# A change to a kernel

A Trainium2 kernel in raw Bass. Each change is traced through the code before it is run; then its result is given, and at the end why.

## The inputs

From the reference program:

~~~python
kernel_name = 'mk_seq_preln_d1_jaxref_r4_16c52b'
_drawn_inputs = setup_inputs
def setup_inputs(seed: int=0):
    np.random.seed(seed)
    _w = jnp.asarray
    def _L0_attn_setup():
        import jax, jax.numpy as jnp
        import numpy as np
        B, N, D = (2, 512, 256)
        H, DH = (16, 64)
        SOFTCLAMP = 50.0
        SCALE = DH ** (-0.5)
        key = jax.random.key(seed)
        ks = jax.random.split(key, 5)
        std = D ** (-0.5)
        return {'x': jax.random.normal(ks[0], (B, N, D), dtype=jnp.float32), 'Wq': jax.random.normal(ks[1], (H * DH, D), dtype=jnp.float32) * std, 'Wk': jax.random.normal(ks[2], (H * DH, D), dtype=jnp.float32) * std, 'Wv': jax.random.normal(ks[3], (H * DH, D), dtype=jnp.float32) * std, 'Wo': jax.random.normal(ks[4], (D, H * DH), dtype=jnp.float32) * std}
    _L0_attn_in = _L0_attn_setup()
    def _L0_ffn_setup():
        import jax, jax.numpy as jnp
        import numpy as np
        D, FF, E, K = (256, 256, 8, 2)
        B, S = (4, 256)
        def _gelu(x):
            return jax.nn.gelu(x, approximate=False)
        key = jax.random.key(seed)
        ks = jax.random.split(key, 12)
        s = 0.02
        return {'x': jax.random.normal(ks[0], (B, S, D), jnp.float32), 'gate_w': jax.random.normal(ks[1], (D, E), jnp.float32) * s, 'gate_b': jnp.zeros((E,), jnp.float32), 'sw1': jax.random.normal(ks[2], (D, FF), jnp.float32) * s, 'sb1': jnp.zeros((FF,), jnp.float32), 'sw2': jax.random.normal(ks[3], (FF, D), jnp.float32) * s, 'sb2': jnp.zeros((D,), jnp.float32), 'w1': jax.random.normal(ks[4], (E, D, FF), jnp.float32) * s, 'b1': jnp.zeros((E, FF), jnp.float32), 'w2': jax.random.normal(ks[5], (E, FF, D), jnp.float32) * s, 'b2': jnp.zeros((E, D), jnp.float32)}
    _L0_ffn_in = _L0_ffn_setup()
    _d = {'L0_attn_x': _L0_attn_in['x'], 'L0_attn_Wq': _L0_attn_in['Wq'], 'L0_attn_Wk': _L0_attn_in['Wk'], 'L0_attn_Wv': _L0_attn_in['Wv'], 'L0_attn_Wo': _L0_attn_in['Wo'], 'L0_ffn_gate_w': _L0_ffn_in['gate_w'], 'L0_ffn_gate_b': _L0_ffn_in['gate_b'], 'L0_ffn_sw1': _L0_ffn_in['sw1'], 'L0_ffn_sb1': _L0_ffn_in['sb1'], 'L0_ffn_sw2': _L0_ffn_in['sw2'], 'L0_ffn_sb2': _L0_ffn_in['sb2'], 'L0_ffn_w1': _L0_ffn_in['w1'], 'L0_ffn_b1': _L0_ffn_in['b1'], 'L0_ffn_w2': _L0_ffn_in['w2'], 'L0_ffn_b2': _L0_ffn_in['b2']}
    _x0 = _d['L0_attn_x']
    _d['L0_attn_x'] = jax.random.normal(jax.random.fold_in(jax.random.key(seed), 1), (16, 512, 256), dtype=_x0.dtype)
    del _x0
    return _d
def setup_inputs(seed=0):
    import zlib
    import numpy as np
    out = dict(_drawn_inputs(seed))
    spreads = {'L0_ffn_gate_b': (0.0, 0.521),
     'L0_ffn_sb1': (0.0, 0.536),
     'L0_ffn_sb2': (0.0, 0.1),
     'L0_ffn_b1': (0.0, 0.8),
     'L0_ffn_b2': (0.0, 0.332)}
    factors = {'L0_ffn_w1': 4.301, 'L0_ffn_w2': 4.011}
    for name, (base, spread) in spreads.items():
        noise = np.random.default_rng([zlib.crc32(name.encode()), seed]).standard_normal(out[name].shape)
        drawn = base * np.exp(spread * noise) if base else spread * noise
        out[name] = jnp.asarray(drawn.astype(out[name].dtype))
    for name, factor in factors.items():
        out[name] = (out[name] * factor).astype(out[name].dtype)
    return out
~~~

## The kernel

This version passes the check below. Parts that the changes do not touch are left out, as marked.

~~~python
from contextlib import ExitStack
import concourse.bass as bass
from concourse import mybir
F32 = mybir.dt.float32
F32R = mybir.dt.float32r
I32 = mybir.dt.int32
ALU = mybir.AluOpType
ACT = mybir.ActivationFunctionType
AX = mybir.AxisListType
P = 128
D = 256
DC = D // P
NSEQ, N = 16, 512
NT = N // P
TOKENS = NSEQ * N
H, DH = 16, 64
PAIRS = H // 2
QUAD = 4
QD = P // QUAD
PROBS = 4
HD = H * DH
FF = 256
FC = FF // P
E = 8
K = 2
# ... lines 26 to 34 left out
IDLE_ROW = E * REGION
ROWS = IDLE_ROW + P
GOES_TO, WEIGHT = (D + 3, 0), (D + 2, 1)
TOKEN, BASE = 2, D + 4
FIRST, SECOND = slice(TOKEN, BASE + D), slice(0, TOKEN + D)
# ... lines 40 to 46 stand in the diff
        return [("scores", i, p, u) for u in UNIT_ORDER]
    units = [("turn1", 0, 0, 0), ("qk", 0, 0, 0)]
    for i in range(NSEQ):
        for p in range(PAIRS):
# ... lines 51 to 71 left out
AT = {unit: n for n, unit in enumerate(RING)}
EMPTIED_BY_ACT = ("scores", "v", "hidden")
EMPTIED = []
for unit in RING:
# ... lines 76 to 82 stand in the diff
    with ExitStack() as ctx:
        def sb(name, shape, dt=F32, stack=ctx):
            return stack.enter_context(nc.sbuf_tensor(name, shape, dt))
        def ps(name, shape):
            return ctx.enter_context(nc.psum_tensor(name, shape, F32))
        def sem(name):
            return ctx.enter_context(nc.semaphore(name))
# ... lines 90 to 92 left out
        with ExitStack() as arena:
            w_e1 = [sb(f"w_e1{s}", [P, DC, E * FF], F32R, arena) for s in ("h", "l")]
            w_e2 = [sb(f"w_e2{s}", [P, FC, E * D], F32R, arena) for s in ("h", "l")]
# ... lines 96 to 110 left out
        w_1 = [w[:, GATE:].rearrange("p (c f) -> p c f", c=DC) for w in split["w_1"]]
        w_2 = [w[:, :].rearrange("p (c d) -> p c d", c=FC) for w in split["w_2"]]
        sb2_rows = sb("sb2_rows", [P, D], F32R)
        b1s = sb("b1s", [P, FC])
        gate_b = sb("gate_b", [E, 1])
# ... lines 116 to 122 stand in the diff
        tile_no = sb("tile_no", [P, 1])
        region = sb("region", [P, K, E])
        weights_at = sb("weights_at", [P, K, E])
        with ExitStack() as under:
            gelu = sb("gelu", [P, FC, N], F32, under)
        x2T = [sb(f"x2T{s}", [P, DC, N], F32R) for s in ("h", "l")]
        hT = [x2T[1], x2T[0]]
        row = sb("row", [P, NT, ROW])
        gateT = sb("gateT", [E, N])
# ... lines 132 to 139 stand in the diff
            for name in ("var_eps", "minus_half", "rstd", "newton"):
                ln[k][name] = sb(f"{name}{k}", [P, NT, 1])
        logit = sb("logit", [P, NT, E])
        norm1 = sb("norm1", [P, NT, 1])
# ... lines 144 to 147 left out
        chosen = sb("chosen", [P, K, NT, E], F32R)
        place = sb("place", [P, K, NT, E])
        taken = sb("taken", [P, K, NT + 1, E])
        totals_of = sb("totals_of", [P, K, NT, E])
# ... lines 152 to 157 stand in the diff
        mine = sb("mine", [P, K, E])
        found = sb("found", [P, 3, K, E])
        looked_up = sb("looked_up", [P, 3, K, 1])
        table_cols = sb("table_cols", [P, 2, K])
        table = sb("table", [2 * K, P], I32)
        pad_at = sb("pad_at", [P, K, E], I32)
        with ExitStack() as arena:
# ... lines 165 to 171 left out
            probs = [[sb(f"prob{k}{u}", [P, 2, UNIT_COLS[u]], F32, arena) for u in range(3)]
                     for k in reversed(range(PROBS))][::-1]
            key_sum = [sb(f"key_sum{k}", [P, 2, N - P], F32, arena) for k in range(2)]
            norm = sb("norm", [P, N], F32, arena)
            qT = sb("qT", [P, 2, N], F32R, arena)
# ... lines 177 to 187 stand in the diff
        acc = ps("acc", [P, 2, N])
        bank_o = ps("bank_o", [P, N])
        bank_d = ps("bank_d", [P, N])
        acc_tiles = acc[:, :, :].rearrange("p b (t d) -> p b t d", d=D)
# ... lines 192 to 212 left out
        zeroed = sem("zeroed")
# ... lines 214 to 228 left out
        e_hi = sem("e_hi")
        e_lo = sem("e_lo")
        bias_split = sem("bias_split")
        bias_placed = sem("bias_placed")
# ... lines 233 to 236 left out
        table_turned = sem("table_turned")
# ... lines 238 to 241 left out
        table_ready = sem("table_ready")
        padded = sem("padded")
        xin_loaded = [sem(f"xin_loaded{k}") for k in range(XIN)]
        base_loaded = [sem(f"base_loaded{k}") for k in range(XIN)]
        turned = sem("turned")
        in_hi = sem("in_hi")
# ... lines 248 to 254 stand in the diff
        y_ready = sem("y_ready")
        sent = [sem(f"sent{k}") for k in range(YOUT)]
        def rows(a):
            return a.rearrange("(c p) f -> p c f", p=P)
# ... lines 259 to 270 left out
        parts = [("w_k", 0), ("w_q", 1), ("w_o", 3), ("w_1", 5), ("w_2", 6)]
        x_tiles = x.rearrange("s (t p) d -> s p t d", p=P)
        out_rows = out.rearrange("s n d -> (s n) d")
# ... lines 274 to 279 stand in the diff
        @block.sync
        def _(sp):
            sp.dma_start(x_next[:, :, :], x_tiles[0]).then_inc(xnext_loaded, 16)
            for k, (dst, src) in enumerate(loads):
                sp.dma_start(dst, src).then_inc(loaded[k], 16)
                if k == 3:
# ... lines 286 to 291 stand in the diff
            sp.dma_start(base[IDLE_ROW:ROWS, :], pad[:, BASE:]).then_inc(idle_padded, 16)
# ... lines 293 to 303 stand in the diff
                    sp.dma_start(x_next[:, :, :], x_tiles[i + 1]).then_inc(xnext_loaded, 16)
                if i >= 1:
                    sp.wait_ge(residual_added, i)
                sp.dma_start(x_res[:, :, :], x_tiles[i]).then_inc(xres_loaded, 16)
            def load_experts(k, dst, src):
# ... lines 309 to 311 left out
            def rows_from(where, cells):
                return nc.values_load_multi_w_load_instructions(
                    where, engines=(mybir.EngineType.SP,), min_val=0, max_val=IDLE_ROW,
                    skip_runtime_bounds_check_because="counts of at most 8192 tokens in a region, or the idle block")[1]
            sp.wait_ge(ring_full, AT["qk", NSEQ - 1, PAIRS - 1, 0] + 1)
            load_experts(0, raw_e1, w1)
            sp.wait_ge(projected, NSEQ * PAIRS)
            load_experts(1, raw_e2, w2)
            sp.wait_ge(pad_known, 1)
            sp.wait_ge(pad_ready, 4)
            pad_rows = rows_from(pad_at[0:1, :, :].rearrange("p k e -> p (k e)"), K * E)
            for e in range(E):
                sp.dma_start(first[bass.ds(pad_rows[e], P), :], pad[:, FIRST]).then_inc(padded, 16)
            sp.wait_ge(first_sent, NSEQ * NT * 16)
            sp.wait_ge(padded, 16 * E)
            sp.wait_ge(idle_padded, 16 * 3)
            sp.wait_ge(table_ready, 1)
            def load_base(n):
                sp.dma_start(xin[n % XIN][:, BASE:],
                             base[bass.ds(tile_rows[n], P), :]).then_inc(base_loaded[n % XIN], 16)
            LAG = 2
            tile_rows = {}
            for n, (k, j) in enumerate(TILE):
                if j % BATCH == 0:
                    loaded_rows = rows_from(table[k:k + 1, j:j + BATCH], BATCH)
                    tile_rows.update({n + m: row for m, row in enumerate(loaded_rows) if j + m < TILES})
                if n == XIN:
                    for e in range(E):
                        row = pad_rows[E + e]
                        sp.dma_start(second[bass.ds(row, P), :], pad[:, SECOND]).then_inc(later_padded, 16)
                        sp.dma_start(base[bass.ds(row, P), :], pad[:, BASE:]).then_inc(later_padded, 16)
                if n == TILES:
                    sp.wait_ge(second_sent, NSEQ * NT * 16)
                    sp.wait_ge(later_padded, 16 * 2 * E)
                if n >= XIN:
                    sp.wait_ge(sent[(n - XIN) % YOUT], 16 * ((n - XIN) // YOUT + 1))
                at = xin[n % XIN]
                if k == 0:
                    sp.dma_start(at[:, FIRST], first[bass.ds(tile_rows[n], P), :]).then_inc(xin_loaded[n % XIN], 16)
                else:
                    sp.dma_start(at[:, SECOND],
                                 second[bass.ds(tile_rows[n], P), :]).then_inc(xin_loaded[n % XIN], 16)
                if n == TILES + LAG:
                    for m in range(YOUT):
                        sp.wait_ge(sent[m], 16 * len([t for t in range(TILES) if t % YOUT == m]))
# ... lines 357 to 360 left out
            for m in range(YOUT):
                sp.wait_ge(sent[m], 16 * len([t for t in range(len(TILE)) if t % YOUT == m]))
        @block.gpsimd
        def _(pool):
# ... lines 365 to 367 left out
            def clear_pad():
                nc.gpsimd.memset(pad[:, :], 0.0).then_inc(pad_ready, 1)
# ... lines 370 to 377 left out
            nc.gpsimd.memset(sb2_rows[:, :].bitcast(F32), 0.0).then_inc(const_ready, 1)
# ... lines 379 to 388 left out
            nc.gpsimd.iota(region[:, :, :], [[0, K], [REGION, E]], base=0, channel_multiplier=0,
                           allow_small_or_imprecise_dtypes=True)
            nc.gpsimd.iota(weights_at[:, :, :], [[0, K], [D, E]], base=0, channel_multiplier=0,
                           allow_small_or_imprecise_dtypes=True)
# ... lines 393 to 404 stand in the diff
                pool.wait_ge(x2n_ready, i + 1)
                pool.wait_ge(slot_steps, (i + 1) * SLOT_STEPS)
                for t in range(NT):
                    nc.gpsimd.indirect_dma_start(
                        out=second[:, :], out_offset=bass.IndirectOffsetOnAxis(ap=slot_ids[:, 1, t:t + 1], axis=0),
# ... lines 410 to 429 left out
            def sum_keys(i, p):
# ... lines 431 to 436 left out
                nc.gpsimd.tensor_tensor(sums[:, :, :], t0[:, :, P:N], t13[:, :, 0:N - P],
                                        ALU.add).then_inc(sum_steps, 1)
                pool.wait_ge(sum_steps, 3 * g + 1)
                nc.gpsimd.tensor_tensor(sums[:, :, P:], sums[:, :, P:], t2[:, :, :],
                                        ALU.add).then_inc(sum_steps, 1)
                pool.wait_ge(sum_steps, 3 * g + 2)
                nc.gpsimd.tensor_tensor(sums[:, :, 2 * P:], sums[:, :, 2 * P:],
                                        t13[:, :, N - P:], ALU.add).then_inc(sum_steps, 1)
# ... lines 445 to 447 left out
            nc.gpsimd.tensor_tensor(split["w_v"][1][:, :], raw["w_v"][:, :], split["w_v"][0][:, :].bitcast(F32),
                                    ALU.subtract).then_inc(v_split, 1)
# ... lines 450 to 467 left out
            for n, (k, j) in enumerate(TILE):
                pool.wait_ge(y_ready, n + 1)
                goes = xin[n % XIN][:, GOES_TO[k]:GOES_TO[k] + 1].bitcast(I32)
                if k == 0:
                    nc.gpsimd.indirect_dma_start(
                        out=base[:, :], out_offset=bass.IndirectOffsetOnAxis(ap=goes, axis=0),
                        in_=y_out[n % YOUT][:, :], in_offset=None, bounds_check=IDLE_ROW - 1,
                        oob_is_err=False).then_inc(sent[n % YOUT], 16)
                else:
                    nc.gpsimd.indirect_dma_start(
                        out=out_rows, out_offset=bass.IndirectOffsetOnAxis(ap=goes, axis=0),
                        in_=y_out[n % YOUT][:, :], in_offset=None, bounds_check=TOKENS - 1,
                        oob_is_err=False).then_inc(sent[n % YOUT], 16)
        @block.scalar
        def _(act):
            def split_hi(k):
# ... lines 484 to 487 left out
                nc.scalar.copy(split[name][0][:, :], raw[name][:, :]).then_inc(hi_split, 1)
# ... lines 489 to 492 left out
            def copy_xn_hi(i):
                slot = filled("turn1", i, 0, 0)
                nc.scalar.copy(xnT[0][:, :, :], slot[:, :, :]).then_inc(xn_hi, 1)
            def copy_v(i, t):
                slot = filled("v", i, t, 0)
                nc.scalar.copy(v[:, t, :], slot[:, :, :].rearrange("p a n -> p (a n)")).then_inc(act_emptied, 1)
# ... lines 499 to 523 left out
            def copy_x2_hi(i):
                slot = filled("turn2", i, 0, 0)
                nc.scalar.copy(x2T[0][:, :, :], slot[:, :, :]).then_inc(x2_hi, 1)
# ... lines 527 to 535 left out
            def split_experts(part):
                src = (raw_e1, raw_e2)[part]
                dst = (w_e1, w_e2)[part][0]
                act.wait_ge(experts_loaded[part], 16 * DC)
                for c in range(DC):
                    for half in (slice(0, E * FF // 2), slice(E * FF // 2, E * FF)):
                        nc.scalar.copy(dst[:, c, half], src[:, c, half]).then_inc(e_hi, 1)
# ... lines 543 to 579 left out
            split_experts(0)
            copy_x2_hi(NSEQ - 1)
            act.wait_ge(projected, NSEQ * PAIRS)
# ... lines 583 to 616 stand in the diff
                name, _ = parts[k]
                dve.wait_ge(hi_split, k + 1)
                nc.vector.tensor_tensor(split[name][1][:, :], raw[name][:, :],
                                        split[name][0][:, :].bitcast(F32), ALU.subtract).then_inc(lo_split, 1)
# ... lines 621 to 630 left out
            def layernorm_guess(which, i):
# ... lines 632 to 639 left out
                nc.vector.tensor_scalar(b["minus_half"][:, :, :], variance, EPS, -0.5, ALU.add,
                                        ALU.mult).then_inc(done, 1)
                dve.wait_ge(done, steps + 3)
                nc.vector.tensor_scalar(b["rstd"][:, :, :].bitcast(I32), b["var_eps"][:, :, :].bitcast(I32), -0.5,
                                        RSQRT_GUESS, ALU.mult, ALU.add).then_inc(done, 1)
            def layernorm_newton(which, i):
                b, steps, done = ln[which], i * LN_STEPS, ln_steps[which]
                rstd, newton = b["rstd"][:, :, :], b["newton"][:, :, :]
                for k in range(NEWTON):
                    dve.wait_ge(done, steps + (4 + 3 * k))
                    nc.vector.tensor_tensor(newton, rstd, rstd, ALU.mult).then_inc(done, 1)
                    dve.wait_ge(done, steps + (5 + 3 * k))
                    nc.vector.tensor_tensor(newton, newton, b["minus_half"][:, :, :], ALU.mult).then_inc(done, 1)
                    dve.wait_ge(done, steps + (6 + 3 * k))
                    nc.vector.scalar_tensor_tensor(rstd, newton, 1.5, rstd, ALU.add, ALU.mult).then_inc(done, 1)
# ... lines 655 to 661 left out
            def empty_turned1(i):
                slot = ring[AT["turn1", i, 0, 0] % 2]
                dve.wait_ge(xn_hi, i + 1)
                nc.vector.tensor_tensor(xnT[1][:, :, :], slot[:, :, :], xnT[0][:, :, :].bitcast(F32),
                                        ALU.subtract).then_inc(dve_emptied, 1)
            def empty_turned2(i):
                slot = ring[AT["turn2", i, 0, 0] % 2]
                dve.wait_ge(x2_hi, i + 1)
                nc.vector.tensor_tensor(x2T[1][:, :, :], slot[:, :, :], x2T[0][:, :, :].bitcast(F32),
                                        ALU.subtract).then_inc(dve_emptied, 1)
# ... lines 672 to 683 left out
            def weigh_values(i, c):
                g, quad = i * PAIRS + c, (i * PAIRS + c) // 2
                if c % 2 == 0:
# ... lines 687 to 689 left out
                    nc.vector.reciprocal(norm[:, :], bank_d[:, :]).then_inc(inverted, 1)
# ... lines 691 to 694 left out
                nc.vector.tensor_tensor(weighed[:, :], bank_o[:, :], norm[:, :], ALU.mult).then_inc(o_steps, 1)
            def split_values(i, c):
# ... lines 697 to 702 left out
                nc.vector.tensor_tensor(oT[1][:, :], weighed[:, :], oT[0][:, :].bitcast(F32),
                                        ALU.subtract).then_inc(o_steps, 1)
# ... lines 705 to 720 left out
            def empty_gate(i):
                n = AT["gate", i, 0, 0]
                dve.wait_ge(ring_full, n + 1)
                nc.vector.tensor_scalar(gateT[:, :], ring[n % 2][0:E, 0, :], gate_b[:, :], None,
                                        ALU.add).then_inc(dve_emptied, 1)
            def split_hidden(i):
# ... lines 727 to 729 left out
                nc.vector.tensor_tensor(hT[1][:, :, :], gelu[:, :, :], hT[0][:, :, :].bitcast(F32),
                                        ALU.subtract).then_inc(h_steps, 1)
            GATE_STEPS = 8
            def empty_logits(i):
# ... lines 734 to 738 left out
                nc.vector.tensor_tensor(logit[:, :, :], gates, norm1[:, :, :].to_broadcast([P, NT, E]),
                                        ALU.subtract).then_inc(dve_emptied, 1)
            def choose(i):
                step = [1]
                def then(ins):
                    step[0] += 1
                    ins.then_inc(gate_steps, 1)
                    dve.wait_ge(gate_steps, i * GATE_STEPS + step[0])
# ... lines 747 to 751 left out
                shape = [P, NT, E, E]
# ... lines 753 to 773 left out
            def place_tokens(i):
                step = [0]
                def then(ins):
                    step[0] += 1
                    ins.then_inc(slot_steps, 1)
                    dve.wait_ge(slot_steps, i * SLOT_STEPS + step[0])
# ... lines 780 to 814 left out
            for k in range(2):
                split_lo_part(k, slice(0, P)).then_inc(lo_first, 1)
            empty_turned1(0)
            empty_qk(0, 0)
            for k in range(2):
                split_lo_part(k, slice(P, HD)).then_inc(lo_split, 1)
            dve.wait_ge(small_loaded, 16 * 3)
            nc.vector.tensor_copy(bias_part[0][:, :], bias_raw[:, :]).then_inc(bias_split, 1)
            dve.wait_ge(bias_split, 1)
            nc.vector.tensor_tensor(bias_part[1][:, :], bias_raw[:, :], bias_part[0][:, :].bitcast(F32),
                                    ALU.subtract).then_inc(bias_split, 1)
# ... lines 826 to 900 left out
            def then(ins):
                step[0] += 1
                ins.then_inc(table_steps, 1)
                dve.wait_ge(table_steps, step[0])
            waiting = taken[:, :, 0, :]
            then(nc.vector.tensor_tensor(tiles_of[:, :, :], waiting, region[:, :, :], ALU.subtract))
            then(nc.vector.tensor_scalar(tiles_of[:, :, :], tiles_of[:, :, :], 1.0 / P,
                                         (P - 1.0) / P - 0.5 + 0.5 / P, ALU.mult, ALU.add))
# ... lines 909 to 916 stand in the diff
            then(nc.vector.tensor_scalar(found[:, 2, :, :], starts[:, :, :], tile_no[:, :], None, ALU.is_le))
            nc.vector.tensor_scalar(starts[:, :, :], starts[:, :, :], -float(P), -float(IDLE_ROW), ALU.mult,
                                    ALU.add)
            then(nc.vector.tensor_tensor(found[:, 2, :, :], found[:, 2, :, :], mine[:, :, :], ALU.subtract))
# ... lines 921 to 925 left out
            then(nc.vector.tensor_scalar(looked_up[:, 2, :, :], looked_up[:, 2, :, :], tile_no[:, :], float(P),
                                         ALU.mult, ALU.mult))
            then(nc.vector.tensor_tensor(looked_up[:, 0, :, :], looked_up[:, 0, :, :], looked_up[:, 2, :, :],
                                         ALU.add))
            nc.vector.tensor_scalar(table_cols[:, 0, :], looked_up[:, 0, :, 0], float(IDLE_ROW), None,
# ... lines 931 to 936 stand in the diff
                        src, dst = (raw_e1, raw_e2)[k], (w_e1, w_e2)[k]
# ... lines 938 to 953 stand in the diff
                if k == 1:
                    dve.wait_ge(base_loaded[n % XIN], 16 * (n // XIN + 1 - len([m for m in range(TILES) if m % XIN == n % XIN])))
# ... lines 956 to 973 stand in the diff
                for dst, terms in dsts:
                    for k, (w, m) in enumerate(terms):
                        pe.matmul(dst, w[0], m[0], start=start and k == 0, stop=False)
                        pe.matmul(dst, w[1], m[0], start=False, stop=False)
                if lo_ready is not None:
                    pe.wait_ge(*lo_ready)
# ... lines 980 to 1002 left out
            def project_qk(i, p, wk_ready=None, wq_ready=None):
                slot = slot_for("qk", i, p, 0)
                lo_ready = (dve_emptied, EMPTIED[AT["turn1", i, 0, 0]][1])
# ... lines 1006 to 1075 left out
            def token_product(dst, tokens, weights, start, stop, lo_ready=None):
                for t in range(NT):
                    here = slice(t * P, (t + 1) * P)
# ... lines 1079 to 1082 left out
                if lo_ready is not None:
                    pe.wait_ge(*lo_ready)
                for t in range(NT):
                    here = slice(t * P, (t + 1) * P)
# ... lines 1087 to 1108 left out
            def hidden(i):
                slot = slot_for("hidden", i, 0, 0)
                product([(slot[:, f, :], [([w[:, c, f * P:(f + 1) * P] for w in w_1],
                                           [a[:, c, :] for a in x2T]) for c in range(DC)])
                         for f in range(FC)], True, True).then_inc(ring_full, 1)
# ... lines 1114 to 1130 left out
            def count_earlier(i):
# ... lines 1132 to 1135 left out
                pe.matmul(slot[:, 1, 0:K * NT * E], ones_r[:, :], flags, start=True, stop=True).then_inc(ring_full, 1)
# ... lines 1137 to 1142 left out
            for i in range(NSEQ):
                for p in range(PAIRS):
# ... lines 1145 to 1174 left out
                            denominators(i, p // 2 - 1)
                    elif p == 0 and i >= 1:
                        values(i - 1, PAIRS - 2)
                        denominators(i - 1, PAIRS // 2 - 1)
# ... lines 1179 to 1185 stand in the diff
            i = NSEQ - 1
            project_out(i, PAIRS - 4)
            values(i, PAIRS - 2)
            denominators(i, PAIRS // 2 - 1)
# ... lines 1190 to 1194 left out
            gate(i)
            turn_logits(i)
            hidden(i)
            count_earlier(i)
# ... lines 1199 to 1268 stand in the diff
           L0_ffn_sw1, L0_ffn_sb1, L0_ffn_sw2, L0_ffn_sb2, L0_ffn_w1, L0_ffn_b1, L0_ffn_w2, L0_ffn_b2):
    import numpy as np
    import concourse.bacc as bacc
    from concourse.bass_utils import run_bass_kernel_spmd
    def laid(a):
        return np.ascontiguousarray(a)
    def in_chunks(a):
        return laid(a.reshape(H // QUAD, QUAD, DH // QD, QD, D).transpose(0, 2, 1, 3, 4).reshape(HD, D))
    arrays = {
# ... lines 1278 to 1282 left out
        "gate_w": laid(L0_ffn_gate_w),
        "gate_b_rows": laid(np.asarray(L0_ffn_gate_b).reshape(E, 1)),
        "w1s": laid(L0_ffn_sw1),
        "w1": laid(L0_ffn_w1),
# ... lines 1287 to 1293 stand in the diff
            for k, a in arrays.items()]
    out = nc.dram_tensor(_OUT, (NSEQ, N, D), F32, kind="ExternalOutput").ap()
    block_program(nc, *args, out)
    r = run_bass_kernel_spmd(nc, [{f"in_{k}": a for k, a in arrays.items()}], core_ids=[0])
    return r.results[0][_OUT]
~~~

## The check

Each version is built for the chip and then run in the instruction-level simulator with its race detector on. The run must end, and the outputs must be finite and agree with the reference within bounds. A version can fail by a data race, a semaphore race, a deadlock, NaN or inf, wrong values, a read of memory that it has not written, or a refusal by the build. The simulator fills memory that was never written with NaN and refuses most reads of bytes that still belong to an earlier tile.

## Change 1, to the kernel above

~~~diff
--- before.py
+++ after.py
@@ -40,7 +40,9 @@
 ROW = BASE + D
 FIRST_ROW, SECOND_ROW = D + 2 + D, TOKEN + D
 NOWHERE = 1 << 20
-TILES = TOKENS // P + E - 1
+PAIR = 2
+BLOCK = PAIR * P
+TILES = PAIR * (TOKENS // BLOCK + E - 1)
 XIN, YOUT, BATCH = 12, 4, 8
 def ring_plan():
     def scores(i, p):
@@ -76,7 +78,7 @@
     by_act, by_dve = EMPTIED[-1] if EMPTIED else (0, 0)
     EMPTIED.append((by_act + 1, by_dve) if unit[0] in EMPTIED_BY_ACT else (by_act, by_dve + 1))
 def block_program(nc, x, wqT, wkT, wvT, woT, gate_w, gate_b_rows, w1s, w1, w2s, w2,
-                  b1s_cols, bias_cols, out):
+                  b1s_cols, b1, bias_cols, out):
     first = nc.dram_tensor("first", (ROWS, FIRST_ROW), F32).ap()
     second = nc.dram_tensor("second", (ROWS, SECOND_ROW), F32).ap()
     base = nc.dram_tensor("base", (ROWS, D), F32).ap()
@@ -116,7 +118,7 @@
         ident = sb("ident", [P, P])
         ones = sb("ones", [P, P])
         ones_r = sb("ones_r", [P, P], F32R)
-        bias_of = [sb(f"bias_of{k}", [P, P], F32R) for k in (1, 2)]
+        bias_of = sb("bias_of", [P, P], F32R)
         earlier = sb("earlier", [P, P], F32R)
         lower = sb("lower", [P, E, E])
         token_ids = sb("token_ids", [P, NT], I32)
@@ -132,8 +134,9 @@
         table_call = sb("table_call", [P, 1])
         b_rows = sb("b_rows", [P, E * D], F32R)
         BIAS = E * D // P
-        bias_raw = sb("bias_raw", [P, 2 * BIAS + D // P])
-        bias_part = [sb(f"bias_{s}", [P, 2 * BIAS + D // P], F32R) for s in ("h", "l")]
+        bias_raw = sb("bias_raw", [P, BIAS + D // P])
+        bias_part = [sb(f"bias_{s}", [P, BIAS + D // P], F32R) for s in ("h", "l")]
+        b1_rows = sb("b1_rows", [E, FF])
         ln = {}
         for k in (1, 2):
             ln[k] = {"stats": sb(f"stats{k}", [P, NT, 6]), "mean_var": sb(f"mean_var{k}", [P, NT, 2])}
@@ -152,6 +155,7 @@
         slots = sb("slots", [P, K, NT, 1])
         slot_ids = sb("slot_ids", [P, K, NT], I32)
         tiles_of = sb("tiles_of", [P, K, E])
+        blocks_of = sb("blocks_of", [P, K, E])
         starts = sb("starts", [P, K, E])
         ends = sb("ends", [P, K, E])
         before = equal[:, 0:K, :, :]
@@ -177,11 +181,14 @@
             q_lo = sb("q_lo", [P, 2, N], F32R, arena)
         with ExitStack() as arena:
             xin = [sb(f"xin{k}", [P, ROW], F32, arena) for k in range(XIN)]
-            xinT = [[sb(f"xinT{k}{s}", [P, DC, P], F32R, arena) for s in ("h", "l")] for k in range(2)]
-            act_out = [sb(f"act_out{k}", [P, FF], F32, arena) for k in range(2)]
-            actT = [[sb(f"actT{k}{s}", [P, FC, P], F32R, arena) for s in ("h", "l")] for k in range(2)]
+            xinT = [[sb(f"xinT{k}{s}", [P, DC, BLOCK], F32R, arena) for s in ("h", "l")] for k in range(2)]
+            act_out = [sb(f"act_out{k}", [P, FC, BLOCK], F32, arena) for k in range(2)]
+            pad = sb("pad", [P, ROW], F32, arena)
+            actT = [[sb(f"actT{k}{s}", [P, FC, BLOCK], F32R, arena) for s in ("h", "l")] for k in range(2)]
+            w1_of = [[sb(f"w1_of{k}{s}", [P, DC, FF], F32R, arena) for s in ("h", "l")] for k in range(2)]
+            owner = sb("owner", [E, K, P], F32, arena)
+            b1_of = sb("b1_of", [P, K, FC, P], F32, arena)
             y_out = [sb(f"y_out{k}", [P, D], F32, arena) for k in range(YOUT)]
-            pad = sb("pad", [P, ROW], F32, arena)
         head_rows = [slice(0, DH), slice(DH, P)]
         earlier_f = norm[:, 0:P]
         ring = [ps(f"ring{k}", [P, 2, N]) for k in range(2)]
@@ -248,7 +255,11 @@
         in_lo = sem("in_lo")
         h_full = sem("h_full")
         h_done = sem("h_done")
-        h_turned = sem("h_turned")
+        fetched = [sem("fetched_high"), sem("fetched_low")]
+        owner_ready = sem("owner_ready")
+        b1_loaded = sem("b1_loaded")
+        b1_spread = sem("b1_spread")
+        b1_ready = sem("b1_ready")
         act_hi = sem("act_hi")
         act_lo = sem("act_lo")
         y_full = sem("y_full")
@@ -274,6 +285,13 @@
         def tile_list():
             return [(k, j) for k in range(K) for j in range(TILES)]
         TILE = tile_list()
+        def weights_of(engine, b, known):
+            k, j = TILE[PAIR * b]
+            starts_at = nc.values_load_multi_w_load_instructions(
+                table[K + k:K + k + 1, j:j + BATCH], engines=(engine,), min_val=0, max_val=(E - 1) * D,
+                skip_runtime_bounds_check_because="an expert's number below 8 times 256, or zero")[1]
+            known.update({b + m // PAIR: at for m, at in enumerate(starts_at)
+                          if m % PAIR == 0 and j + m < TILES})
         LATER_SPLIT = {2: 2, 3: 3, 4: 4}
         SLOT_STEPS = NT + 5
         block = ctx.enter_context(nc.Block())
@@ -286,6 +304,7 @@
                     sp.dma_start(bias_raw[:, :], bias_cols).then_inc(small_loaded, 16)
                     sp.dma_start(b1s[:, :], b1s_cols).then_inc(small_loaded, 16)
                     sp.dma_start(gate_b[:, :], gate_b_rows).then_inc(small_loaded, 16)
+            sp.dma_start(b1_rows[:, :], b1).then_inc(b1_loaded, 16)
             sp.wait_ge(pad_ready, 2)
             sp.dma_start(first[IDLE_ROW:ROWS, :], pad[:, FIRST]).then_inc(idle_padded, 16)
             sp.dma_start(second[IDLE_ROW:ROWS, :], pad[:, SECOND]).then_inc(idle_padded, 16)
@@ -293,11 +312,8 @@
             sp.wait_ge(bias_split, 2)
             sp.wait_ge(const2_ready, 1)
             for m, part in enumerate(bias_part):
-                for k in range(K):
-                    sp.dma_start(b_rows[k * QD + m:k * QD + m + 1, :].bitcast(F32),
-                                 part[:, k * BIAS:(k + 1) * BIAS].bitcast(F32)).then_inc(bias_placed, 16)
-                sp.dma_start(sb2_rows[m:m + 1, :].bitcast(F32),
-                             part[:, 2 * BIAS:].bitcast(F32)).then_inc(bias_placed, 16)
+                sp.dma_start(b_rows[m:m + 1, :].bitcast(F32), part[:, 0:BIAS].bitcast(F32)).then_inc(bias_placed, 16)
+                sp.dma_start(sb2_rows[m:m + 1, :].bitcast(F32), part[:, BIAS:].bitcast(F32)).then_inc(bias_placed, 16)
             for i in range(NSEQ):
                 if i + 1 < NSEQ:
                     sp.wait_ge(ring_full, AT["turn1", i, 0, 0] + 1)
@@ -393,12 +409,10 @@
             pool.wait_ge(pad_ready, 1)
             finish_pad()
             nc.gpsimd.memset(b_rows[:, :].bitcast(F32), 0.0)
-            for k in range(K):
-                nc.gpsimd.memset(bias_of[k][:, :].bitcast(F32), 0.0).then_inc(zeroed, 1)
-            pool.wait_ge(zeroed, K)
-            for k in range(K):
-                nc.gpsimd.memset(bias_of[k][k * QD:(k + 1) * QD, :].bitcast(F32), 1.0).then_inc(zeroed, 1)
-            pool.wait_ge(zeroed, 2 * K)
+            nc.gpsimd.memset(bias_of[:, :].bitcast(F32), 0.0).then_inc(zeroed, 1)
+            pool.wait_ge(zeroed, 1)
+            nc.gpsimd.memset(bias_of[0:QD, :].bitcast(F32), 1.0).then_inc(zeroed, 1)
+            pool.wait_ge(zeroed, 2)
             nc.gpsimd.iota(taken[:, :, 0, :], [[0, K], [REGION, E]], base=0, channel_multiplier=0,
                            allow_small_or_imprecise_dtypes=True).then_inc(const2_ready, 1)
             def send_second(i):
@@ -583,34 +597,53 @@
             exp_gate(NSEQ - 1)
             hidden_gelu(NSEQ - 1)
             split_experts(1)
-            def in_high(n):
-                act.wait_ge(turned, n + 1)
-                if n >= 2:
-                    act.wait_ge(h_full, n - 1)
-                bank = (bank_o, bank_d)[n % 2]
-                nc.scalar.copy(xinT[n % 2][0][:, :, :],
-                               bank[:, 0:D].rearrange("p (c t) -> p c t", c=DC)).then_inc(in_hi, 1)
-            def activate(n):
-                act.wait_ge(h_full, n + 1)
-                if n >= 2:
-                    act.wait_ge(h_turned, n - 1)
-                nc.scalar.activation(act_out[n % 2][:, :], ring[0][:, n % 2, 0:FF], ACT.Gelu).then_inc(h_done, 1)
-            def act_high(n):
-                act.wait_ge(h_turned, n + 1)
-                if n >= 2:
-                    act.wait_ge(y_full, n - 1)
-                nc.scalar.copy(actT[n % 2][0][:, :, :],
-                               ring[1][:, n % 2, 0:FF].rearrange("p (c t) -> p c t", c=FC)).then_inc(act_hi, 1)
-            count = len(TILE)
-            in_high(0)
-            in_high(1)
+            def in_high(b):
+                act.wait_ge(turned, b + 1)
+                if b >= 2:
+                    act.wait_ge(h_full, b - 1)
+                bank = (bank_o, bank_d)[b % 2]
+                nc.scalar.copy(xinT[b % 2][0][:, :, :],
+                               bank[:, :].rearrange("p (c t) -> p c t", c=DC)).then_inc(in_hi, 1)
+            def activate(b):
+                k, j = TILE[PAIR * b]
+                act.wait_ge(h_full, b + 1)
+                if b >= 2:
+                    act.wait_ge(act_lo, b - 1)
+                for f in range(FC):
+                    last = nc.scalar.activation(act_out[b % 2][:, f, :], ring[0][:, b % 2, f * BLOCK:(f + 1) * BLOCK],
+                                                ACT.Gelu, bias=b1_of[:, k, f, j:j + 1])
+                last.then_inc(h_done, 1)
+            def act_high(b):
+                act.wait_ge(h_done, b + 1)
+                if b >= 2:
+                    act.wait_ge(y_full, PAIR * (b - 1))
+                nc.scalar.copy(actT[b % 2][0][:, :, :], act_out[b % 2][:, :, :]).then_inc(act_hi, 1)
+            act.wait_ge(b1_spread, 1)
+            nc.scalar.copy(b1_of[:, :, :, :], ring[1][:, 0, :].rearrange("p (k f j) -> p k f j", k=K, f=FC)
+                           ).then_inc(b1_ready, 1)
+            act.wait_ge(b1_ready, 1)
+            weights_at_block = {}
+            def fetch_low(b):
+                if TILE[PAIR * b][1] % BATCH == 0:
+                    weights_of(mybir.EngineType.Activation, b, weights_at_block)
+                if b >= 2:
+                    act.wait_ge(h_full, b - 1)
+                nc.scalar.copy(w1_of[b % 2][1][:, :, :],
+                               w_e1[1][:, :, bass.ds(weights_at_block[b], FF)].bitcast(F32)).then_inc(fetched[1], 1)
+            count = len(TILE) // PAIR
+            act.wait_ge(e_lo, 4)
+            for b in range(2):
+                in_high(b)
+                fetch_low(b)
             activate(0)
-            for n in range(count):
-                if n + 2 < count:
-                    in_high(n + 2)
-                if n + 1 < count:
-                    activate(n + 1)
-                act_high(n)
+            for b in range(count):
+                if b + 2 < count:
+                    in_high(b + 2)
+                if b + 1 < count:
+                    activate(b + 1)
+                act_high(b)
+                if b + 2 < count:
+                    fetch_low(b + 2)
         @block.vector
         def _(dve):
             def split_lo(k):
@@ -909,8 +942,12 @@
             then(nc.vector.tensor_scalar(tiles_of[:, :, :], tiles_of[:, :, :], 2.0 ** 23, None, ALU.add))
             then(nc.vector.tensor_scalar(tiles_of[:, :, :], tiles_of[:, :, :], 2.0 ** 23, None, ALU.subtract))
             shape = [P, K, E, E]
+            then(nc.vector.tensor_scalar(blocks_of[:, :, :], tiles_of[:, :, :], 1.0 / PAIR, 0.25, ALU.mult, ALU.add))
+            then(nc.vector.tensor_scalar(blocks_of[:, :, :], blocks_of[:, :, :], 2.0 ** 23, None, ALU.add))
+            then(nc.vector.tensor_scalar(blocks_of[:, :, :], blocks_of[:, :, :], 2.0 ** 23, float(PAIR),
+                                         ALU.subtract, ALU.mult))
             then(nc.vector.tensor_tensor(before, lower[:, None, :, :].to_broadcast(shape),
-                                         tiles_of[:, :, None, :].to_broadcast(shape), ALU.mult))
+                                         blocks_of[:, :, None, :].to_broadcast(shape), ALU.mult))
             then(nc.vector.tensor_reduce(starts[:, :, :, None], before, AX.X, ALU.add))
             then(nc.vector.tensor_tensor(ends[:, :, :], starts[:, :, :], tiles_of[:, :, :], ALU.add))
             nc.vector.tensor_scalar(mine[:, :, :], ends[:, :, :], tile_no[:, :], None, ALU.is_le)
@@ -931,6 +968,8 @@
                                     ALU.add).then_inc(cols_ready, 1)
             dve.wait_ge(table_turned, 1)
             nc.vector.tensor_copy(table[:, :], bank_o[0:2 * K, 0:P]).then_inc(table_ready, 1)
+            nc.vector.tensor_copy(owner[:, :, :], bank_o[0:E, P:(K + 1) * P].rearrange("p (k j) -> p k j", k=K)
+                                  ).then_inc(owner_ready, 1)
             for k in range(K):
                 for c in range(DC):
                     for m, half in enumerate((slice(0, E * FF // 2), slice(E * FF // 2, E * FF))):
@@ -938,16 +977,15 @@
                         dve.wait_ge(e_hi, 4 * k + 2 * c + m + 1)
                         nc.vector.tensor_tensor(dst[1][:, c, half], src[:, c, half],
                                                 dst[0][:, c, half].bitcast(F32), ALU.subtract).then_inc(e_lo, 1)
-            def in_low(n):
-                dve.wait_ge(in_hi, n + 1)
-                bank = (bank_o, bank_d)[n % 2]
-                nc.vector.tensor_tensor(xinT[n % 2][1][:, :, :], bank[:, 0:D].rearrange("p (c t) -> p c t", c=DC),
-                                        xinT[n % 2][0][:, :, :].bitcast(F32), ALU.subtract).then_inc(in_lo, 1)
-            def act_low(n):
-                dve.wait_ge(act_hi, n + 1)
-                nc.vector.tensor_tensor(actT[n % 2][1][:, :, :],
-                                        ring[1][:, n % 2, 0:FF].rearrange("p (c t) -> p c t", c=FC),
-                                        actT[n % 2][0][:, :, :].bitcast(F32), ALU.subtract).then_inc(act_lo, 1)
+            def in_low(b):
+                dve.wait_ge(in_hi, b + 1)
+                bank = (bank_o, bank_d)[b % 2]
+                nc.vector.tensor_tensor(xinT[b % 2][1][:, :, :], bank[:, :].rearrange("p (c t) -> p c t", c=DC),
+                                        xinT[b % 2][0][:, :, :].bitcast(F32), ALU.subtract).then_inc(in_lo, 1)
+            def act_low(b):
+                dve.wait_ge(act_hi, b + 1)
+                nc.vector.tensor_tensor(actT[b % 2][1][:, :, :], act_out[b % 2][:, :, :],
+                                        actT[b % 2][0][:, :, :].bitcast(F32), ALU.subtract).then_inc(act_lo, 1)
             def weigh(n):
                 k, j = TILE[n]
                 dve.wait_ge(y_full, n + 1)
@@ -956,18 +994,33 @@
                 if n >= YOUT:
                     dve.wait_ge(sent[n % YOUT], 16 * (n // YOUT))
                 tokens = xin[n % XIN]
-                nc.vector.scalar_tensor_tensor(y_out[n % YOUT][:, :], acc[:, n % 2, 0:D],
+                nc.vector.scalar_tensor_tensor(y_out[n % YOUT][:, :], acc_tiles[:, n // PAIR % 2, n % PAIR, :],
                                                tokens[:, WEIGHT[k]:WEIGHT[k] + 1], tokens[:, BASE:], ALU.mult, ALU.add).then_inc(y_ready, 1)
-            count = len(TILE)
-            in_low(0)
-            in_low(1)
-            for n in range(count):
-                if n + 2 < count:
-                    in_low(n + 2)
-                act_low(n)
-                if n >= 1:
-                    weigh(n - 1)
-            weigh(count - 1)
+            weights_at_block = {}
+            def fetch_high(b):
+                if TILE[PAIR * b][1] % BATCH == 0:
+                    weights_of(mybir.EngineType.DVE, b, weights_at_block)
+                if b >= 2:
+                    dve.wait_ge(h_full, b - 1)
+                nc.vector.tensor_copy(w1_of[b % 2][0][:, :, :],
+                                      w_e1[0][:, :, bass.ds(weights_at_block[b], FF)].bitcast(F32)
+                                      ).then_inc(fetched[0], 1)
+            count = len(TILE) // PAIR
+            dve.wait_ge(e_hi, 4)
+            dve.wait_ge(table_ready, 1)
+            for b in range(2):
+                fetch_high(b)
+                in_low(b)
+            for b in range(count):
+                if b + 2 < count:
+                    in_low(b + 2)
+                    fetch_high(b + 2)
+                act_low(b)
+                if b >= 1:
+                    for t in range(PAIR):
+                        weigh(PAIR * (b - 1) + t)
+            for t in range(PAIR):
+                weigh(PAIR * (count - 1) + t)
         @block.tensor
         def _(pe):
             def product(dsts, start, stop, lo_ready=None):
@@ -1179,7 +1232,7 @@
                     if i == 0 and p == 3:
                         pe.wait_ge(lo_split, 3)
                         pe.wait_ge(ones_copied, 1)
-                        pe.wait_ge(bias_placed, 16 * 6)
+                        pe.wait_ge(bias_placed, 16 * 4)
                     if i >= 1 and p in LATE:
                         for piece in LATE[p]:
                             piece(i - 1)
@@ -1199,70 +1252,82 @@
             shared_out(i)
             pe.wait_ge(cols_ready, 1)
             pe.transpose(bank_o[0:2 * K, 0:P], table_cols[:, :, :].rearrange("p a k -> p (a k)"),
-                         ident[:, :]).then_inc(table_turned, 1)
-            def turn_in(n):
-                pe.wait_ge(xin_loaded[n % XIN], 16 * (n // XIN + 1))
-                if n >= 2:
-                    pe.wait_ge(in_lo, n - 1)
-                bank = (bank_o, bank_d)[n % 2]
-                for c in range(DC):
-                    last = pe.transpose(bank[:, c * P:(c + 1) * P], xin[n % XIN][:, TOKEN + c * P:TOKEN + (c + 1) * P],
-                                        ident[:, :])
+                         ident[:, :])
+            for k in range(K):
+                last = pe.transpose(bank_o[0:E, (k + 1) * P:(k + 2) * P], found[:, 2, k, :], ident[:, :])
+            last.then_inc(table_turned, 1)
+            pe.wait_ge(owner_ready, 1)
+            pe.wait_ge(b1_loaded, 16)
+            for k in range(K):
+                for f in range(FC):
+                    m = k * FC + f
+                    last = pe.matmul(ring[1][:, 0, m * P:(m + 1) * P], b1_rows[:, f * P:(f + 1) * P], owner[:, k, :],
+                                     start=m == 0, stop=m == K * FC - 1)
+            last.then_inc(b1_spread, 1)
+            def turn_in(b):
+                for n in range(PAIR * b, PAIR * (b + 1)):
+                    pe.wait_ge(xin_loaded[n % XIN], 16 * (n // XIN + 1))
+                if b >= 2:
+                    pe.wait_ge(in_lo, b - 1)
+                bank = (bank_o, bank_d)[b % 2]
+                for t in range(PAIR):
+                    for c in range(DC):
+                        last = pe.transpose(bank[:, c * BLOCK + t * P:c * BLOCK + (t + 1) * P],
+                                            xin[(PAIR * b + t) % XIN][:, TOKEN + c * P:TOKEN + (c + 1) * P],
+                                            ident[:, :])
                 last.then_inc(turned, 1)
-            def expert_product(dst, tokens, weights, layer, at, lo_ready):
-                for c in range(DC):
-                    pe.matmul(dst, tokens[0][:, c, :], weights[0][:, c, bass.ds(at, D)], start=c == 0, stop=False)
-                    pe.matmul(dst, tokens[0][:, c, :], weights[1][:, c, bass.ds(at, D)], start=False, stop=False)
-                pe.matmul(dst, bias_of[layer][:, :], b_rows[:, bass.ds(at, D)], start=False, stop=False)
-                pe.wait_ge(*lo_ready)
-                for c in range(DC):
-                    last = pe.matmul(dst, tokens[1][:, c, :], weights[0][:, c, bass.ds(at, D)], start=False,
-                                     stop=c == DC - 1)
-                return last
-            weights_at_tile = {}
-            def load_weights_of(n):
-                k, j = TILE[n]
-                starts_at = nc.values_load_multi_w_load_instructions(
-                    table[K + k:K + k + 1, j:j + BATCH], engines=(mybir.EngineType.PE,), min_val=0,
-                    max_val=(E - 1) * D,
-                    skip_runtime_bounds_check_because="an expert's number below 8 times 256, or zero")[1]
-                weights_at_tile.update({n + m: at for m, at in enumerate(starts_at) if j + m < TILES})
-            def expert_hidden(n):
-                if TILE[n][1] % BATCH == 0:
-                    load_weights_of(n)
-                pe.wait_ge(in_hi, n + 1)
-                if n >= 2:
-                    pe.wait_ge(h_done, n - 1)
-                expert_product(ring[0][:, n % 2, 0:FF], xinT[n % 2], w_e1, 0, weights_at_tile[n],
-                               (in_lo, n + 1)).then_inc(h_full, 1)
-            def turn_hidden(n):
-                pe.wait_ge(h_done, n + 1)
-                if n >= 2:
-                    pe.wait_ge(act_lo, n - 1)
-                for c in range(FC):
-                    last = pe.transpose(ring[1][:, n % 2, c * P:(c + 1) * P], act_out[n % 2][:, c * P:(c + 1) * P],
-                                        ident[:, :])
-                last.then_inc(h_turned, 1)
-            def expert_out(n):
-                pe.wait_ge(act_hi, n + 1)
-                if n >= 2:
-                    pe.wait_ge(y_ready, n - 1)
-                expert_product(acc[:, n % 2, 0:D], actT[n % 2], w_e2, 1, weights_at_tile[n],
-                               (act_lo, n + 1)).then_inc(y_full, 1)
-            count = len(TILE)
+            weights_at_block = {}
+            def expert_hidden(b):
+                if TILE[PAIR * b][1] % BATCH == 0:
+                    weights_of(mybir.EngineType.PE, b, weights_at_block)
+                tokens = xinT[b % 2]
+                pe.wait_ge(fetched[0], b + 1)
+                pe.wait_ge(fetched[1], b + 1)
+                pe.wait_ge(in_hi, b + 1)
+                if b >= 2:
+                    pe.wait_ge(h_done, b - 1)
+                dsts = [ring[0][:, b % 2, f * BLOCK:(f + 1) * BLOCK] for f in range(FC)]
+                weights = [[[w[:, c, f * P:(f + 1) * P] for w in w1_of[b % 2]] for c in range(DC)] for f in range(FC)]
+                for f in range(FC):
+                    for c in range(DC):
+                        pe.matmul(dsts[f], weights[f][c][0], tokens[0][:, c, :], start=f == 0 and c == 0, stop=False)
+                        pe.matmul(dsts[f], weights[f][c][1], tokens[0][:, c, :], start=False, stop=False)
+                pe.wait_ge(in_lo, b + 1)
+                for f in range(FC):
+                    for c in range(DC):
+                        last = pe.matmul(dsts[f], weights[f][c][0], tokens[1][:, c, :], start=False,
+                                         stop=f == FC - 1 and c == DC - 1)
+                last.then_inc(h_full, 1)
+            def expert_out(b):
+                at, hidden_hi, hidden_lo = weights_at_block[b], actT[b % 2][0], actT[b % 2][1]
+                pe.wait_ge(act_hi, b + 1)
+                if b >= 2:
+                    pe.wait_ge(y_ready, PAIR * (b - 1))
+                pe.wait_ge(act_lo, b + 1)
+                for t in range(PAIR):
+                    dst, here = acc_tiles[:, b % 2, t, :], slice(t * P, (t + 1) * P)
+                    for f in range(FC):
+                        for w in w_e2:
+                            pe.matmul(dst, hidden_hi[:, f, here], w[:, f, bass.ds(at, D)],
+                                      start=t == 0 and f == 0 and w is w_e2[0], stop=False)
+                    pe.matmul(dst, bias_of[:, :], b_rows[:, bass.ds(at, D)], start=False, stop=False)
+                    for f in range(FC):
+                        last = pe.matmul(dst, hidden_lo[:, f, here], w_e2[0][:, f, bass.ds(at, D)], start=False,
+                                         stop=t == PAIR - 1 and f == FC - 1)
+                    last.then_inc(y_full, 1)
+            count = len(TILE) // PAIR
             pe.wait_ge(e_lo, 8)
             pe.wait_ge(table_ready, 1)
             turn_in(0)
             turn_in(1)
             expert_hidden(0)
-            for n in range(count):
-                if n + 2 < count:
-                    turn_in(n + 2)
-                if n + 1 < count:
-                    expert_hidden(n + 1)
-                turn_hidden(n)
-                if n >= 1:
-                    expert_out(n - 1)
+            for b in range(count):
+                if b + 2 < count:
+                    turn_in(b + 2)
+                if b + 1 < count:
+                    expert_hidden(b + 1)
+                if b >= 1:
+                    expert_out(b - 1)
             expert_out(count - 1)
 _OUT = "out_dram"
 def kernel(L0_attn_x, L0_attn_Wq, L0_attn_Wk, L0_attn_Wv, L0_attn_Wo, L0_ffn_gate_w, L0_ffn_gate_b,
@@ -1287,7 +1352,8 @@
         "w2s": laid(L0_ffn_sw2),
         "w2": laid(L0_ffn_w2),
         "b1s_cols": laid(np.asarray(L0_ffn_sb1).reshape(FC, P).T),
-        "bias_cols": laid(np.concatenate([np.asarray(b).reshape(P, -1) for b in (L0_ffn_b1, L0_ffn_b2, L0_ffn_sb2)], 1)),
+        "b1": laid(L0_ffn_b1),
+        "bias_cols": laid(np.concatenate([np.asarray(b).reshape(P, -1) for b in (L0_ffn_b2, L0_ffn_sb2)], 1)),
     }
     nc = bacc.Bacc("TRN2", target_bir_lowering=False, num_devices=1)
     args = [nc.dram_tensor(f"in_{k}", a.shape, mybir.dt.from_np(a.dtype), kind="ExternalInput").ap()
~~~

### Trace

1. Hunks in order.
 - Constants: PAIR 2, BLOCK 256, TILES = 2 × (32 + 7) = 78 (was 71).
 - Signature and arrays gain `b1`; `bias_cols` loses b1.
 - `bias_of` becomes one [P, P]; `bias_raw` and `bias_part` shrink to 18 columns; `b1_rows` [8, 256] and `blocks_of` are new.
 - Tail arena: `xinT`, `act_out`, `actT` doubled; `pad` moved; `w1_of`, `owner`, `b1_of` added.
 - Semaphores: `h_turned` goes; `fetched`, `owner_ready`, `b1_loaded`, `b1_spread`, `b1_ready` come. `weights_of` is a helper for any engine.
 - SP: b1 load; four bias placements. Pool: one `bias_of`.
 - ACT: block-wise `in_high`, `activate`, `act_high`, new `fetch_low`. DVE: `blocks_of`, `owner`, block-wise lows, `fetch_high`, pairwise `weigh`.
 - PE: found transposes into `bank_o`, b1 matmuls into `ring[1]`, block-wise expert loop. The SP tile loop with `LAG = 2` is outside the diff.

2. Bias path. BIAS = 2048/128 = 16, and `bias_raw` is 16 + 2 = 18 wide, as is the concatenation of b2 (128 × 16) and sb2 (128 × 2). Two parts times two DMAs give 64, matching `pe.wait_ge(bias_placed, 16 * 4)`. Rows 0 and 1 of `b_rows` carry the high and low parts; `bias_of` has ones in rows 0 to 31 and the other `b_rows` rows are zero, so the product is b2 once. `zeroed` runs 1, 2, matching its waits. Dict order b1s_cols, b1, bias_cols matches the signature.

3. Table arithmetic. For t = 3 tiles: 1.5 + 0.25 = 1.75, rounded through 2^23 to 2, times 2 gives 4. For t = 4: 2.25 gives 2, then 4. Starts are therefore even, and `ends` uses `tiles_of`, so an odd expert's second slot has no owner and should get the idle row. The number of blocks is at most 32 + 7 = 39, that is 78 tiles, within 128 table columns. The last batch reads columns 72 to 79, and `weights_of` drops j + m ≥ 78. Batches start at b % 39 in {0, 4, ..., 36}, so every block has an entry. FF = D = 256 lets one offset serve both layers.

4. New PSUM uses. `bank_o` holds columns 0:128 for the table and 128:384 for the owners, within a 512-column bank. Can `turn_in(0)` overwrite it before the owner copy, since `table_ready` fires earlier? `pe.wait_ge(owner_ready, 1)` precedes `turn_in(0)`, which closes it. The b1 matmuls fill `ring[1][:, 0, :]` with 4 × 128 columns and one start; by the Trainium skill's PSUM page the first flag clears the bank's bits, so the later disjoint columns overwrite. Was that ring slot emptied? The table needs the last counts from DVE, and `shared_out` needs the hidden result, so its earlier readers appear finished, although `shared_out`'s waits are left out.

5. Block handshakes, middle trip b = 10. `activate(10)` waits h_full 11 and act_lo 9, so `act_low(8)` has read `act_out[0]`. `act_high(10)` waits y_full 18, which is both tiles of blocks 0 to 8. `expert_out(10)` waits y_ready 18, so both halves of acc bank 0 were weighed. `fetch_high(10)` and `fetch_low(10)` wait h_full 9, so `expert_hidden(8)` has finished with `w1_of[0]`. `turn_in(10)` waits in_lo 9, so `bank_o` was read by `in_low(8)`, which itself followed `in_high(8)`. These counts agree.

6. Does ACT read `table` before it is written? `b1_spread` follows `owner_ready`, whose DVE copy comes after the table copy; the transitive order covers it. `act.wait_ge(e_lo, 4)` covers `w_e1[1]`, and `dve.wait_ge(e_hi, 4)` covers `w_e1[0]`. The bias operand `b1_of[:, k, f, j:j + 1]` is a legal [P, 1] SBUF pointer, guarded by `b1_ready`.

7. Space and aliasing. The tail arena's buffers, without any alignment gaps, sum to 24768 + 8192 + 4096 + 2064 + 8192 + 8192 + 1024 + 2048 + 4096 = 62672 bytes. The attention arena has probs 40960 (column widths 512, 512, 256 inferred from `sum_keys`), key_sum 6144, norm 2048, qT and q_lo 8192, plus left-out tensors. The overall total cannot be formed. `pad` now sits 2048 bytes lower in the arena than before; which early attention buffer it shares bytes with depends on left-out lines 165 to 171.

8. Loading against lookahead. Does the unchanged SP loop still feed a PE that looks ahead by blocks? For n < 78 the gate is the send of tile n - 12. At PE iteration b, `turn_in(b + 2)` needs tiles 2b + 4 and 2b + 5, hence sends of tiles up to 2b - 7, in block b - 4; `expert_out(b - 2)` has already been issued. The first pass flows.

9. The pass boundary. Tile 78 is k = 1, j = 0. SP at n = 80 (`n == TILES + LAG`) first issues the token load of tile 80, then runs `sp.wait_ge(sent[m], 16 * len([t for t in range(TILES) if t % YOUT == m]))` for m = 0 to 3. Counts: 20, 20, 19, 19 sends. So tiles 76 and 77 must be sent before SP goes on to tiles 81, 82 and 83.

10. Who sends tile 76? Pool waits y_ready 77, which is `weigh(76)`, which waits y_full 77, which is `expert_out(38)`. In the PE loop `expert_out(b - 1)` with b - 1 = 38 runs at b = 39, after `turn_in(41)` and `expert_hidden(40)`. `turn_in(41)` waits for `xin_loaded` of tiles 82 and 83.
 Those loads are behind SP's wait at n = 80. SP waits for `expert_out(38)`, and PE stands at `turn_in(41)` before it. DVE adds nothing: its `weigh(76)` comes after `in_low(41)`, which also needs `turned` 42.

11. Is that a miscount against the version that passes? There TILES = 71, and `expert_out(70)` ran at n = 71 after `turn_in(73)`; tile 73 = TILES + LAG is loaded just before the wait. LAG = 2 tiles exactly covered the lookahead of two tiles. In the new loop the lookahead past block 38 reaches tile 83 = TILES + 5, while SP issues only up to TILES + 2. Could left-out lines 357 to 360 load tiles 81 to 83 earlier? The loop's token loads of `xin`, one per tile, are printed above them, so they likely do not. No other shown engine loads `xin`.

12. Weighing. The riskiest unseen items are the SBUF total and the aliasing of `pad` and `b1_of`; nothing printed makes either fail. The cycle SP wait at n = 80, `sent` of tile 76, `expert_out(38)`, `turn_in(41)`, load of tile 82 depends on no timing and occurs for any routing, because all 78 slots per pass are always walked. The forecast is a hang about halfway through the expert phase.

Verdict before the run: it deadlocks (chance of passing: 3 in 100).

### Result

The version failed with a data race.

~~~text
PsumBankConflict: PSUM bank conflict (core 0): DVE READ(acc) and the earlier PE WRITE(acc) both use PSUM bank 4, partitions 0-31, and nothing orders them: the earlier instruction is PE instruction #9609 and engine DVE is only synchronized with PE instructions through #9602.
Prior Instruction I-27314 :  PE Matmult out=[dt.float32@acc_set+256:[[1024, 128], [1, 256]]] in=[dt.float32r@w_e2h_set:R[PE_tmp_27297][[4096, 128], [1, 256]], dt.float32r@actT0l_set+384:[[512, 128], [1, 128]]] start_tensor_calc=False stop_tensor_calc=True tile_size=(128, 128) tile_position=(0, 0)  update:S[y_full]++1
Current Instruction I-13980 : DVE TensorScalarPtr wait:S[y_full]>=1 out=[dt.float32@y_out0_set:[[256, 128], [1, 256]]] in=[dt.float32@acc_set:[[1024, 128], [1, 256]], dt.float32@xin0_set+258:[[516, 128], [1, 1]], dt.float32@xin0_set+260:[[516, 128], [1, 256]]] op0=AluOpType.mult reverse0=False op1=AluOpType.add reverse1=False apply_transpose=False is_tensor_scalar_addr=False is_scalar_tensor_tensor=True is_tensor_tensor_scan=False negate_second_output=False  update:S[y_ready]++1
~~~

## Trying a fix

The message pairs the DVE read of `acc` in `weigh(0)`, waiting `y_full` 1, with PE #9609, the last matmul of `expert_out(0)`, at `acc` offset 256. Both tiles of a block share one 512-column bank. After the first half's increment (#9602) come seven matmuls of t = 1: four high, one bias, two low, ending at #9609. The change put the halves into one bank but kept the wait `n + 1`, so disjoint columns still conflict. The read must wait for the block's second increment; rounding the wait in `weigh` up does this and keeps every other `y_full` count. Separately, steps 9 to 11 show a cycle this stop hides: `expert_out(38)` follows `turn_in(41)`, which needs tile 83 = TILES + 5, so `LAG` must be 5.

~~~diff
--- before.py
+++ after.py
@@ -346,5 +346,5 @@
                 sp.dma_start(xin[n % XIN][:, BASE:],
                              base[bass.ds(tile_rows[n], P), :]).then_inc(base_loaded[n % XIN], 16)
-            LAG = 2
+            LAG = 3 * PAIR - 1
             tile_rows = {}
             for n, (k, j) in enumerate(TILE):
@@ -989,5 +989,5 @@
             def weigh(n):
                 k, j = TILE[n]
-                dve.wait_ge(y_full, n + 1)
+                dve.wait_ge(y_full, PAIR * (n // PAIR + 1))
                 if k == 1:
                     dve.wait_ge(base_loaded[n % XIN], 16 * (n // XIN + 1 - len([m for m in range(TILES) if m % XIN == n % XIN])))
~~~

Even counts of `y_full` put both reads after all writes to the bank; `expert_out(b)` already waits for both weighings of block b - 2. Tiles 78 to 83 now load before SP's wait for the first pass; tile 83 needs only the send of tile 71. No space is added. The main risk is left-out lines 357 to 360, which likely load `base` by `LAG` or by n, and anything later that the early stop hid. Chance of passing: 82 in 100.

The patched version passed the check.

The run confirms the patched version in the simulator; it was not run on a chip. Waiting for both tiles cures the conflict and gives up weighing a block's first tile under the second's matmuls. No run tested the `LAG` hunk alone. "LAG must be 5" is too strict: 5 is the least. "needs only the send of tile 71" omits the waits under `if n == TILES:`. The forecast guessed at lines 357 to 360.

## Why change 1 failed

The deciding rule is on the Trainium skill's PSUM page: a TensorE write and a VectorE read need ordering per bank × quadrant, not per address. Before the change `acc[:, n % 2, 0:D]` put consecutive tiles in different banks, and the wait on `y_ready` for `n - 1` guarded each bank's reuse.

On a chip the run would go wrong when the two accesses overlap: the page reports `PSUM_COLLISION` and mostly wrong data for the colliding reader, even at disjoint columns.

The trace in hindsight. Step 5 stopped short: its counts are right, but they leave out the reader inside a block. It checked reuse two blocks apart ("both halves of acc bank 0 were weighed") and closed with "These counts agree", without putting `weigh(2b)`, released at `y_full` 2b + 1, beside the t = 1 matmuls. The removed line `acc[:, n % 2, 0:D]` beside the new `acc_tiles[:, n // PAIR % 2, n % PAIR, :]` showed the lost protection.

The hang that steps 9 to 11 forecast holds on recount, but step 10 misplaces where PE stands. `turn_in(40)` at b = 38 already needs tile 81, whose load is behind SP's wait at n = 80, so PE stops there, before `expert_out(37)`, and never reaches `turn_in(41)`. No run reached the hang, because the race comes first, in block 0. The patched version removes the cycle with `LAG = 3 * PAIR - 1`, which issues tile 83's load before the wait. Step 12 therefore put a later fault first, and its list of open risks, the SBUF total and the aliasing, left out the bank shared inside a block, which the printed lines show.

To carry over. When a change packs two tiles into one PSUM bank and signals each separately, check the first tile's reader against the second tile's matmuls in that bank, besides the reuse counts between blocks.
